# A change to a kernel

A Trainium2 kernel in Tile for eight cores. Each change is traced through the code before it is run; then its result is given, and at the end why.

## The inputs

From the reference program:

~~~python
kernel_name = 'mk_prb_d1_jaxref_r8_0222c1'
~~~

The reference program's inputs, by name, type and shape, before any split over the cores:

~~~text
L0_attn_q_input: bfloat16 [4, 512, 256]
L0_attn_Wq: bfloat16 [256, 256]
L0_attn_bq: bfloat16 [256]
L0_attn_Wk: bfloat16 [16, 256]
L0_attn_bk: bfloat16 [16]
L0_attn_Wv: bfloat16 [16, 256]
L0_attn_bv: bfloat16 [16]
L0_attn_Wo: bfloat16 [256, 256]
L0_attn_bo: bfloat16 [256]
L0_ffn_w_router: bfloat16 [256, 32]
L0_ffn_corr_bias: bfloat16 [32]
L0_ffn_gate_w: bfloat16 [32, 256, 176]
L0_ffn_up_w: bfloat16 [32, 256, 176]
L0_ffn_down_w: bfloat16 [32, 176, 256]
L0_ffn_sh_gate_w: bfloat16 [256, 352]
L0_ffn_sh_up_w: bfloat16 [256, 352]
L0_ffn_sh_down_w: bfloat16 [352, 256]
~~~

## The kernel

This version passes the check below. Lines that stand in the diff are not repeated here, as marked.

~~~python
import concourse.bass as bass
import concourse.tile as tile
from concourse import mybir
from concourse.masks import make_identity
BF = mybir.dt.bfloat16
F32 = mybir.dt.float32
ALU = mybir.AluOpType
ACT = mybir.ActivationFunctionType
AX = mybir.AxisListType
T = 512
NT = 4
D = 256
E = 32
# ... lines 14 to 24 stand in the diff
        "L0_attn_q_input": (b, None, None),
        "L0_attn_Wq": ("hbm", None),
        "L0_attn_bq": ("hbm",),
        "L0_attn_Wo": (None, "hbm"),
        "L0_ffn_gate_w": ("hbm", None, None),
        "L0_ffn_up_w": ("hbm", None, None),
        "L0_ffn_down_w": ("hbm", None, None),
        "L0_ffn_sh_gate_w": (None, "hbm"),
        "L0_ffn_sh_up_w": (None, "hbm"),
        "L0_ffn_sh_down_w": ("hbm", None),
    }
def kernel(tc, ins, outs):
# ... lines 37 to 70 stand in the diff
        nc.vector.memset(bq_r[:], 0.0)
# ... lines 72 to 109 stand in the diff
                                compare_op=ALU.is_gt, fill=0.0)
        nmask = cp.tile([128, 128], F32, name="nmask")
# ... lines 112 to 260 stand in the diff
            s, j = h // 4, h % 4
            o = po.tile([128, NT, 17], F32, name="o_ps", tag="o")
            loc = {}
            for blocks in ((0,), (1, 3), (2,)):
                t = pa.tile([128, T], F32, name="st_ps", tag="at")
                c0 = 0
# ... lines 267 to 273 stand in the diff
                nc.scalar.activation(out=p[:, 0:c0], in_=t[:, 0:c0], func=ACT.Exp)
                for sb in blocks:
                    c = loc[sb][1]
                    nc.gpsimd.tensor_tensor(out=p[:, c : c + 128], in0=p[:, c : c + 128], in1=umask[:], op=ALU.mult)
            for n in range(NT):
                for sb in range(n + 1):
                    p, c = loc[sb]
                    c += (n - sb) * 128
                    nc.tensor.matmul(o[:, n, :], lhsT=p[:, c : c + 128], rhs=v1[:, sb, :], start=(sb == 0), stop=(sb == n))
            den = kp.tile([128, NT], F32, name="den")
            nc.vector.tensor_scalar(out=den[:], in0=o[:, :, 16], scalar1=1e-37, scalar2=None, op0=ALU.max)
# ... lines 285 to 308 stand in the diff
            nc.tensor.transpose(t[:, n * 128 : (n + 1) * 128], at[:, n, :], ident[:])
        nc.vector.tensor_copy(out=atT[:].rearrange("p n t -> p (n t)"), in_=t[:])
        po_sb = ap.tile([128, NT, D], BF, name="po_sb")
        every = ap.tile([128, NT, 8, D], BF, name="every")
        fin = ap.tile([128, NT, 4, D], BF, name="fin")
        out_r = out[:, :, :].rearrange("b (n p) d -> n p b d", p=128)
        with tc.collective(replica_groups=ALL8, shared_outs=[every[:]], sems=4) as cc:
            for n in range(NT):
                ts = slice(n * 128, (n + 1) * 128)
                y = pg.tile([128, D], F32, name="y_ps", tag="gu")
                nc.tensor.matmul(y[:], lhsT=atT[:, n, :], rhs=woT[:], start=True, stop=False)
                for jt in range(JT):
                    r = 128 if jt < JT - 1 else 48
                    nc.tensor.matmul(y[:], lhsT=hT[0:r, jt, ts], rhs=dw[0:r, jt, :], start=False, stop=(jt == JT - 1))
                nc.vector.scalar_tensor_tensor(out=po_sb[:, n, :], in0=xb[:, n, :], scalar=0.5, in1=y[:], op0=ALU.mult, op1=ALU.add)
                cc.remote_dma_broadcast_einops(every[:, n, :, :], po_sb[:, n, :], remote_sem=cc.sems[n], repeat="R p f -> S p R f")
            for n in range(NT):
                cc.wait_inc(cc.sems[n], 16, acquire=[every[:, n, :, :]])
                ev = every[:, n, :, :].rearrange("p (b two) d -> p b two d", two=2)
                nc.vector.tensor_tensor(out=fin[:, n, :, :], in0=ev[:, :, 0, :], in1=ev[:, :, 1, :], op=ALU.add)
                nc.sync.dma_start(out=out_r[n], in_=fin[:, n, :, :])
~~~

## The check

Each version is built for the chip and then run in the instruction-level simulator with its race detector on. The run must end, and the outputs must be finite and agree with the reference within bounds. A version can fail by a data race, a semaphore race, a deadlock, NaN or inf, wrong values, a read of memory that it has not written, or a refusal by the build. The simulator fills memory that was never written with NaN and refuses most reads of bytes that still belong to an earlier tile. Tile gives a tile its slot at its first write; tiles of one tag take their slots in the order in which the code first writes them, while other ready work may be reordered; a deadlock over slots is found when the kernel is built.

## Change 1, to the kernel above

~~~diff
--- before.py
+++ after.py
@@ -14,11 +14,12 @@
 EL = 16
 M = 176
 NH = 8
-HD = 16
-ROWS = EL * M
-JR = ROWS // 128
+JG = 11
+JR = 2 * JG
 JT = JR + 2
+SAFE2 = 4900.0
 ALL8 = [list(range(8))]
+PE, DVE, ACTE, POOL = (mybir.EngineType.PE, mybir.EngineType.DVE, mybir.EngineType.Activation, mybir.EngineType.Pool)
 def input_shard_spec():
     b = ("core_a", "core_b")
     return {
@@ -37,34 +38,62 @@
     nc = tc.nc
     out = outs[0]
     x_d = ins["L0_attn_q_input"]
-    half = nc.sync.partition_id() % 2
-    c_scr = nc.dram_tensor("c_scr", [E * 11, T], BF)
     with (
         tc.sbuf_pool(name="const", bufs=1) as cp,
         tc.sbuf_pool(name="wts", bufs=1) as wp,
         tc.sbuf_pool(name="act", bufs=1) as ap,
         tc.sbuf_pool(name="small", bufs=1) as sp,
         tc.sbuf_pool(name="work", bufs=4) as kp,
-        tc.psum_pool(name="ps_gu", bufs=5) as pg,
-        tc.psum_pool(name="ps_at", bufs=2) as pa,
+        tc.psum_pool(name="ps_gu", bufs=4) as pg,
+        tc.psum_pool(name="ps_at", bufs=3) as pa,
         tc.psum_pool(name="ps_o", bufs=1) as po,
     ):
         x_sb = ap.tile([128, NT, D], BF, name="x_sb")
         xr = x_d[0, :, :].rearrange("(n p) d -> p n d", p=128)
         nc.sync.dma_start(out=x_sb[:, 0:2, :], in_=xr[:, 0:2, :])
         nc.scalar.dma_start(out=x_sb[:, 2:4, :], in_=xr[:, 2:4, :])
-        wr = wp.tile([128, 2, E], BF, name="wr")
-        wr_src = ins["L0_ffn_w_router"][:, :].rearrange("(k p) e -> p k e", p=128)
-        nc.gpsimd.dma_start(out=wr[:], in_=wr_src)
-        cbias = wp.tile([128, E], BF, name="cbias")
-        nc.gpsimd.dma_start(out=cbias[:], in_=ins["L0_ffn_corr_bias"][:].partition_broadcast(128))
         wq_sb = wp.tile([128, D], BF, name="wq_sb")
         nc.scalar.dma_start(out=wq_sb[:], in_=ins["L0_attn_Wq"][:, :])
         wkv_sb = wp.tile([32, D], BF, name="wkv_sb")
         nc.gpsimd.dma_start(out=wkv_sb[0:16, :], in_=ins["L0_attn_Wk"][:, :])
         nc.gpsimd.dma_start(out=wkv_sb[16:32, :], in_=ins["L0_attn_Wv"][:, :])
+        wr = wp.tile([128, 2, E], BF, name="wr")
+        nc.sync.dma_start(out=wr[:], in_=ins["L0_ffn_w_router"][:, :].rearrange("(p k) e -> p k e", k=2))
+        bqs = wp.tile([1, 128], BF, name="bqs")
+        bks = wp.tile([1, 16], BF, name="bks")
+        bvs = wp.tile([1, 16], BF, name="bvs")
+        nc.gpsimd.dma_start(out=bqs[:], in_=ins["L0_attn_bq"][:].unsqueeze(0))
+        nc.gpsimd.dma_start(out=bks[:], in_=ins["L0_attn_bk"][:].unsqueeze(0))
+        nc.gpsimd.dma_start(out=bvs[:], in_=ins["L0_attn_bv"][:].unsqueeze(0))
+        gw = wp.tile([128, EL + 1, 2, M], BF, name="gw")
+        uw = wp.tile([128, EL + 1, 2, M], BF, name="uw")
+        dw = wp.tile([128, JT, D], BF, name="dw")
+        nc.sync.dma_start(out=gw[:, EL, :, :], in_=ins["L0_ffn_sh_gate_w"][:, :].rearrange("(p k) m -> p k m", k=2))
+        nc.sync.dma_start(out=uw[:, EL, :, :], in_=ins["L0_ffn_sh_up_w"][:, :].rearrange("(p k) m -> p k m", k=2))
+        for e0 in (0, 4, 8, 12):
+            for w, nm in ((gw, "L0_ffn_gate_w"), (uw, "L0_ffn_up_w")):
+                nc.sync.dma_start(out=w[:, e0 : e0 + 4, :, :], in_=ins[nm][e0 : e0 + 4, :, :].rearrange("e (p k) m -> p e k m", k=2))
+        cbias = wp.tile([128, E], BF, name="cbias")
+        nc.gpsimd.dma_start(out=cbias[:], in_=ins["L0_ffn_corr_bias"][:].partition_broadcast(128))
         wo_sb = wp.tile([128, 2, 128], BF, name="wo_sb")
         nc.gpsimd.dma_start(out=wo_sb[:], in_=ins["L0_attn_Wo"][:, :].rearrange("(n p) h -> p n h", p=128))
+        bo_b = wp.tile([128, D], BF, name="bo_b")
+        nc.gpsimd.dma_start(out=bo_b[:], in_=ins["L0_attn_bo"][:].partition_broadcast(128))
+        for g in range(2):
+            for q in range(8):
+                nc.sync.dma_start(out=dw[q * 16 : (q + 1) * 16, g * JG : (g + 1) * JG, :],
+                                  in_=ins["L0_ffn_down_w"][g * 8 + q, :, :].rearrange("(j r) h -> r j h", r=16))
+        nc.sync.dma_start(out=dw[:, JR, :], in_=ins["L0_ffn_sh_down_w"][0:128, :])
+        nc.sync.dma_start(out=dw[0:48, JR + 1, :], in_=ins["L0_ffn_sh_down_w"][128:176, :])
+        pid = nc.gpsimd.partition_id()
+        e_lo = (pid % 2) * EL
+        ident = cp.tile([128, 128], BF, name="ident")
+        make_identity(nc, ident[:])
+        ones = cp.tile([128, T], BF, name="ones")
+        nc.vector.memset(ones[:], 1.0)
+        eps = sp.tile([128, 1], F32, name="eps")
+        nc.vector.memset(eps[:], 1e-5)
+        nc.scalar.preload_act_table_set("natural_log_exp_and_others")
         bq_r = wp.tile([1, 2, 4, 32], BF, name="bq_r")
         bk_r = wp.tile([1, 4, 32], BF, name="bk_r")
         bv_r = wp.tile([1, 17], BF, name="bv_r")
@@ -72,38 +101,14 @@
         nc.vector.memset(bk_r[:], 0.0)
         nc.vector.memset(bk_r[:, :, 16:17], 1.0)
         nc.vector.memset(bv_r[:], 1.0)
-        bqs = wp.tile([1, 128], BF, name="bqs")
-        bks = wp.tile([1, 16], BF, name="bks")
-        bvs = wp.tile([1, 16], BF, name="bvs")
-        nc.gpsimd.dma_start(out=bqs[:], in_=ins["L0_attn_bq"][:].unsqueeze(0))
-        nc.gpsimd.dma_start(out=bks[:], in_=ins["L0_attn_bk"][:].unsqueeze(0))
-        nc.gpsimd.dma_start(out=bvs[:], in_=ins["L0_attn_bv"][:].unsqueeze(0))
-        nc.gpsimd.tensor_copy(out=bq_r[:, :, :, 0:16], in_=bqs[:].rearrange("o (s j d) -> o s j d", s=2, j=4))
-        for j in range(4):
-            nc.gpsimd.tensor_copy(out=bk_r[:, j, 0:16], in_=bks[:])
-        nc.gpsimd.tensor_copy(out=bv_r[:, 0:16], in_=bvs[:])
-        bo_b = wp.tile([128, D], BF, name="bo_b")
-        nc.gpsimd.dma_start(out=bo_b[:], in_=ins["L0_attn_bo"][:].partition_broadcast(128))
-        NCOL = JT * 128 - 80
-        gw = wp.tile([128, 2, NCOL], BF, name="gw")
-        uw = wp.tile([128, 2, NCOL], BF, name="uw")
-        dw = wp.tile([128, JT, D], BF, name="dw")
-        for e0, e1 in ((0, 3), (3, 8), (8, 12), (12, 16)):
-            for k in range(2):
-                for w, nm in ((gw, "L0_ffn_gate_w"), (uw, "L0_ffn_up_w")):
-                    nc.sync.dma_start(
-                        out=w[:, k, e0 * M : e1 * M].rearrange("p (e m) -> p e m", m=M),
-                        in_=ins[nm][e0:e1, k * 128 : (k + 1) * 128, :].rearrange("e p m -> p e m"),
-                    )
-        nc.sync.dma_start(out=gw[:, :, ROWS:NCOL], in_=ins["L0_ffn_sh_gate_w"][:, :].rearrange("(k p) m -> p k m", p=128))
-        nc.sync.dma_start(out=uw[:, :, ROWS:NCOL], in_=ins["L0_ffn_sh_up_w"][:, :].rearrange("(k p) m -> p k m", p=128))
-        nc.sync.dma_start(out=dw[:, 0:JR, :], in_=ins["L0_ffn_down_w"][:, :, :].rearrange("e m h -> (e m) h").rearrange("(j p) h -> p j h", p=128))
-        nc.sync.dma_start(out=dw[:, JR, :], in_=ins["L0_ffn_sh_down_w"][0:128, :])
-        nc.sync.dma_start(out=dw[0:48, JR + 1, :], in_=ins["L0_ffn_sh_down_w"][128:176, :])
-        ident = cp.tile([128, 128], BF, name="ident")
-        make_identity(nc, ident[:])
-        ones = cp.tile([128, T], BF, name="ones")
-        nc.vector.memset(ones[:], 1.0)
+        wqT = wp.tile([128, 2, 2, 4, 32], BF, name="wqT")
+        wkT = wp.tile([128, 2, 4, 32], BF, name="wkT")
+        wvT = wp.tile([128, 2, 17], BF, name="wvT")
+        kz = ap.tile([128, 4, T], BF, name="kz")
+        nc.vector.memset(wqT[:], 0.0)
+        nc.vector.memset(wkT[:], 0.0)
+        nc.vector.memset(wvT[:], 0.0)
+        nc.vector.memset(kz[:], 0.0)
         umask = cp.tile([128, 128], BF, name="umask")
         nc.gpsimd.memset(umask[:], 1.0)
         nc.gpsimd.affine_select(out=umask[:], in_=umask[:], pattern=[[1, 128]], base=0, channel_multiplier=-1,
@@ -112,149 +117,162 @@
         nc.gpsimd.memset(nmask[:], 0.0)
         nc.gpsimd.affine_select(out=nmask[:], in_=nmask[:], pattern=[[-1, 128]], base=0, channel_multiplier=1,
                                 compare_op=ALU.is_gt, fill=-1e30)
-        nc.gpsimd.memset(nmask[0:1, 0:1], 0.0)
-        wqT = wp.tile([128, 2, 2, 4, 32], BF, name="wqT")
-        nc.gpsimd.memset(wqT[:], 0.0)
-        wkT = wp.tile([128, 2, 4, 32], BF, name="wkT")
-        nc.gpsimd.memset(wkT[:], 0.0)
-        wvT = wp.tile([128, 2, 17], BF, name="wvT")
-        nc.gpsimd.memset(wvT[:], 0.0)
+        warm = pg.tile([128, T], F32, name="warm", tag="gu")
+        for i in range(10):
+            nc.tensor.matmul(warm[:], lhsT=ones[:, 0:128], rhs=ones[:], start=True, stop=True)
         woT = wp.tile([128, D], BF, name="woT")
-        for k in range(2):
-            t = pa.tile([128, 512], BF, name="tp", tag="at")
-            nc.tensor.transpose(t[:, 0:128], wq_sb[:, k * 128 : (k + 1) * 128], ident[:])
-            nc.tensor.transpose(t[:, 128:160], wkv_sb[:, k * 128 : (k + 1) * 128], ident[0:32, 0:32])
-            nc.tensor.transpose(t[:, 256:384], wo_sb[:, k, :], ident[:])
-            nc.vector.tensor_copy(out=wqT[:, k, :, :, 0:16], in_=t[:, 0:128].rearrange("p (s j d) -> p s j d", s=2, j=4))
-            nc.vector.tensor_copy(out=wkT[:, k, :, 0:16], in_=t[:, 128:144].unsqueeze(1).broadcast_to([128, 4, 16]))
-            nc.vector.tensor_copy(out=wvT[:, k, 0:16], in_=t[:, 144:160])
-            nc.vector.tensor_copy(out=woT[:, k * 128 : (k + 1) * 128], in_=t[:, 256:384])
+        def prep_qkv():
+            for k in range(2):
+                t = pa.tile([128, 160], BF, name="tp", tag="at")
+                nc.tensor.transpose(t[:, 0:128], wq_sb[:, k::2], ident[:])
+                nc.tensor.transpose(t[:, 128:160], wkv_sb[:, k::2], ident[0:32, 0:32])
+                nc.vector.tensor_copy(out=wqT[:, k, :, :, 0:16], in_=t[:, 0:128].rearrange("p (s j d) -> p s j d", s=2, j=4))
+                nc.vector.tensor_copy(out=wkT[:, k, :, 0:16], in_=t[:, 128:144].unsqueeze(1).broadcast_to([128, 4, 16]))
+                nc.vector.tensor_copy(out=wvT[:, k, 0:16], in_=t[:, 144:160])
+        def prep_wo():
+            t = pa.tile([128, D], BF, name="tpo", tag="at")
+            for k in range(2):
+                nc.tensor.transpose(t[:, k * 128 : (k + 1) * 128], wo_sb[:, k, :], ident[:])
+            nc.scalar.copy(out=woT[:], in_=t[:])
         stats = sp.tile([128, NT, 6], F32, name="stats")
         mv = sp.tile([128, NT, 2], F32, name="mv")
         rstd = sp.tile([128, NT], F32, name="rstd")
         xn = ap.tile([128, NT, D], BF, name="xn")
         xnT = ap.tile([128, 2, T], BF, name="xnT")
         xT = ap.tile([128, 2, T], BF, name="xT")
-        eps = sp.tile([128, 1], F32, name="eps")
-        nc.vector.memset(eps[:], 1e-5)
-        nc.scalar.preload_act_table_set("natural_log_exp_and_others")
-        for n in range(NT):
-            nc.vector.bn_stats(out=stats[:, n, :], in_=x_sb[:, n, :])
-            nc.vector.bn_aggr(out=mv[:, n, :], in_=stats[:, n, :])
-            nc.scalar.activation(out=rstd[:, n : n + 1], in_=mv[:, n, 1:2], func=ACT.Ln, bias=eps[:])
-            nc.scalar.activation(out=rstd[:, n : n + 1], in_=rstd[:, n : n + 1], func=ACT.Exp, scale=-0.5)
-            nc.vector.tensor_scalar(out=xn[:, n, :], in0=x_sb[:, n, :], scalar1=mv[:, n, 0:1], scalar2=rstd[:, n : n + 1],
-                                    op0=ALU.subtract, op1=ALU.mult)
-            sl = slice(n * 128, (n + 1) * 128)
-            t = pg.tile([128, 2, 128], BF, name="xtp", tag="gu")
-            for k in range(2):
-                nc.tensor.transpose(t[:, k, :], x_sb[:, n, k * 128 : (k + 1) * 128], ident[:])
-            nc.scalar.copy(out=xT[:, :, sl], in_=t[:])
-            t = pg.tile([128, 2, 128], BF, name="xntp", tag="gu")
-            for k in range(2):
-                nc.tensor.transpose(t[:, k, :], xn[:, n, k * 128 : (k + 1) * 128], ident[:])
-            nc.vector.tensor_copy(out=xnT[:, :, sl], in_=t[:])
-        xb = ap.tile([128, NT, D], F32, name="xb")
-        for n in range(NT):
-            nc.gpsimd.tensor_tensor(out=xb[:, n, :], in0=x_sb[:, n, :], in1=bo_b[:], op=ALU.add)
-        lg = pa.tile([128, NT + 1, E], F32, name="lg", tag="at")
-        for k in range(2):
-            nc.tensor.matmul(lg[:, NT, :], lhsT=ones[:, 0:128], rhs=wr[:, k, :], start=(k == 0), stop=(k == 1))
-        for n in range(NT):
-            for k in range(2):
-                nc.tensor.matmul(lg[:, n, :], lhsT=xT[:, k, n * 128 : (n + 1) * 128], rhs=wr[:, k, :], start=(k == 0), stop=(k == 1))
-        r1 = sp.tile([128, NT, E], F32, name="r1")
-        sc = sp.tile([128, NT, E], F32, name="sc")
-        sfc = sp.tile([128, NT, E], F32, name="sfc")
-        csb = sp.tile([128, E], F32, name="csb")
-        nc.vector.tensor_copy(out=csb[:], in_=lg[:, NT, :])
-        nc.vector.tensor_tensor(out=r1[:], in0=csb[:].unsqueeze(1).broadcast_to([128, NT, E]),
-                                in1=mv[:, :, 0:1].broadcast_to([128, NT, E]), op=ALU.mult)
-        nc.vector.tensor_tensor(out=r1[:], in0=lg[:, 0:NT, :], in1=r1[:], op=ALU.subtract)
-        nc.vector.tensor_tensor(out=r1[:], in0=r1[:], in1=rstd[:].unsqueeze(2).broadcast_to([128, NT, E]), op=ALU.mult)
-        nc.scalar.activation(out=sc[:], in_=r1[:], func=ACT.Exp, scale=-1.0)
-        nc.vector.tensor_scalar(out=sc[:], in0=sc[:], scalar1=1.0, scalar2=None, op0=ALU.add)
-        nc.vector.reciprocal(out=sc[:], in_=sc[:])
-        nc.vector.tensor_tensor(out=sfc[:], in0=sc[:], in1=cbias[:].unsqueeze(1).broadcast_to([128, NT, E]), op=ALU.add)
-        v4 = sfc[:].rearrange("p n (g a b) -> p (n g) a b", a=2, b=2)
-        mx = sp.tile([128, NT * 8, 2], F32, name="mx")
-        mn = sp.tile([128, NT * 8, 2], F32, name="mn")
-        gs = sp.tile([128, NT * 8], F32, name="gs")
-        nc.vector.tensor_tensor(out=mx[:], in0=v4[:, :, :, 0], in1=v4[:, :, :, 1], op=ALU.max)
-        nc.vector.tensor_tensor(out=mn[:], in0=v4[:, :, :, 0], in1=v4[:, :, :, 1], op=ALU.min)
-        nc.vector.tensor_tensor(out=mn[:], in0=mx[:], in1=mn[:], op=ALU.add)
-        nc.vector.tensor_tensor(out=gs[:], in0=mx[:, :, 0], in1=mx[:, :, 1], op=ALU.add)
-        nc.vector.tensor_tensor(out=mn[:, :, 0], in0=mn[:, :, 0], in1=mn[:, :, 1], op=ALU.max)
-        nc.vector.tensor_tensor(out=gs[:], in0=gs[:], in1=mn[:, :, 0], op=ALU.max)
-        t8 = sp.tile([128, NT, 8], F32, name="t8")
-        for n in range(NT):
-            nc.vector.max(out=t8[:, n, :], in_=gs[:, n * 8 : (n + 1) * 8])
-        pen = sp.tile([128, NT, 8], F32, name="pen")
-        gs3 = gs[:].rearrange("p (n g) -> p n g", g=8)
-        nc.vector.tensor_tensor(out=pen[:], in0=gs3, in1=t8[:, :, 3:4].broadcast_to([128, NT, 8]), op=ALU.is_lt)
-        msk = sp.tile([128, NT, E], F32, name="msk")
-        nc.vector.scalar_tensor_tensor(
-            out=msk[:].rearrange("p n (g a) -> p (n g) a", a=4),
-            in0=pen[:].rearrange("p n g -> p (n g)").unsqueeze(2).broadcast_to([128, NT * 8, 4]), scalar=-1e30,
-            in1=sfc[:].rearrange("p n (g a) -> p (n g) a", a=4), op0=ALU.mult, op1=ALU.add)
-        t8b = sp.tile([128, NT, 8], F32, name="t8b")
-        for n in range(NT):
-            nc.vector.max(out=t8b[:, n, :], in_=msk[:, n, :])
-        nc.vector.tensor_tensor(out=msk[:], in0=msk[:], in1=t8b[:, :, 5:6].broadcast_to([128, NT, E]), op=ALU.is_ge)
-        cmb = sp.tile([128, NT, E], BF, name="cmb")
-        nc.vector.tensor_tensor(out=cmb[:], in0=msk[:], in1=sc[:], op=ALU.mult)
-        ct_ps = pa.tile([E, T], BF, name="ct_ps", tag="at")
-        for n in range(NT):
-            nc.tensor.transpose(ct_ps[:, n * 128 : (n + 1) * 128], cmb[:, n, :], ident[:])
-        cT = sp.tile([E, T], BF, name="cT")
-        nc.vector.tensor_copy(out=cT[:], in_=ct_ps[:])
-        nc.sync.dma_start(out=c_scr[:, :].rearrange("(e r) t -> e r t", r=11), in_=cT[:].unsqueeze(1).broadcast_to([E, 11, T]))
-        cB = ap.tile([128, JR, T], BF, name="cB")
-        mine = c_scr[bass.ds(half * (EL * 11), EL * 11), :].rearrange("(j q) t -> q j t", q=8)
-        for q in range(8):
-            nc.sync.dma_start(out=cB[q * 16 : (q + 1) * 16, :, :],
-                              in_=mine[q : q + 1, :, :].broadcast_to([16, JR, T]))
+        for m in range(2):
+            for n in (2 * m, 2 * m + 1):
+                nc.vector.bn_stats(out=stats[:, n, :], in_=x_sb[:, n, :])
+                nc.vector.bn_aggr(out=mv[:, n, :], in_=stats[:, n, :])
+            r2 = rstd[:, 2 * m : 2 * m + 2]
+            nc.scalar.activation(out=r2, in_=mv[:, 2 * m : 2 * m + 2, 1], func=ACT.Ln, bias=eps[:])
+            nc.scalar.activation(out=r2, in_=r2, func=ACT.Exp, scale=-0.5)
+            for n in (2 * m, 2 * m + 1):
+                nc.vector.tensor_scalar(out=xn[:, n, :], in0=x_sb[:, n, :], scalar1=mv[:, n, 0:1], scalar2=rstd[:, n : n + 1],
+                                        op0=ALU.subtract, op1=ALU.mult)
+                t = pg.tile([128, 2, 128], BF, name="xntp", tag="gu")
+                for k in range(2):
+                    nc.tensor.transpose(t[:, k, :], xn[:, n, k::2], ident[:])
+                (nc.vector.tensor_copy if n % 2 else nc.scalar.copy)(out=xnT[:, :, n * 128 : (n + 1) * 128], in_=t[:])
+        prep_qkv()
         qT = ap.tile([128, 2, T], BF, name="qT")
-        for s in range(2):
-            t = pa.tile([128, T], F32, name="q_ps", tag="at")
-            for k in range(2):
-                nc.tensor.matmul(t[:], lhsT=wqT[:, k, s, :, :].rearrange("p j d -> p (j d)"), rhs=xnT[:, k, :], start=(k == 0), stop=False)
-            nc.tensor.matmul(t[:], lhsT=bq_r[:, s, :, :].rearrange("o j d -> o (j d)"), rhs=ones[0:1, :], start=False, stop=True)
-            nc.vector.tensor_scalar(out=qT[:, s, :], in0=t[:], scalar1=0.25, scalar2=None, op0=ALU.mult)
-        kz = ap.tile([128, 4, T], BF, name="kz")
-        nc.gpsimd.memset(kz[:], 0.0)
-        t = pa.tile([128, T], F32, name="k_ps", tag="at")
-        for k in range(2):
-            nc.tensor.matmul(t[:], lhsT=wkT[:, k, :, :].rearrange("p j d -> p (j d)"), rhs=xnT[:, k, :], start=(k == 0), stop=False)
-        nc.tensor.matmul(t[:], lhsT=bk_r[:].rearrange("o j d -> o (j d)"), rhs=ones[0:1, :], start=False, stop=True)
-        for j in range(4):
-            nc.scalar.copy(out=kz[32 * j : 32 * j + 32, j, :], in_=t[32 * j : 32 * j + 32, :])
+        sq = ap.tile([128, 3, T], BF, name="sq")
         v1 = ap.tile([128, NT, 17], BF, name="v1")
-        t = pa.tile([128, NT, 17], F32, name="v_ps", tag="at")
-        for n in range(NT):
-            for k in range(2):
-                nc.tensor.matmul(t[:, n, :], lhsT=xnT[:, k, n * 128 : (n + 1) * 128], rhs=wvT[:, k, :], start=(k == 0), stop=False)
-            nc.tensor.matmul(t[:, n, :], lhsT=ones[0:1, 0:128], rhs=bv_r[:], start=False, stop=True)
-        nc.vector.tensor_copy(out=v1[:], in_=t[:])
+        def proj():
+            nc.tensor.matmul
+            t = pa.tile([128, T], F32, name="k_ps", tag="at")
+            for k in range(2):
+                nc.tensor.matmul(t[:], lhsT=wkT[:, k, :, :].rearrange("p j d -> p (j d)"), rhs=xnT[:, k, :], start=(k == 0), stop=False)
+            nc.tensor.matmul(t[:], lhsT=bk_r[:].rearrange("o j d -> o (j d)"), rhs=ones[0:1, :], start=False, stop=True)
+            for j in range(4):
+                nc.scalar.copy(out=kz[32 * j : 32 * j + 32, j, :], in_=t[32 * j : 32 * j + 32, :])
+            nc.scalar.activation(out=sq[:, 2, :], in_=t[:], func=ACT.Square)
+            for s in range(2):
+                t = pa.tile([128, T], F32, name="q_ps", tag="at")
+                for k in range(2):
+                    nc.tensor.matmul(t[:], lhsT=wqT[:, k, s, :, :].rearrange("p j d -> p (j d)"), rhs=xnT[:, k, :], start=(k == 0), stop=False)
+                nc.tensor.matmul(t[:], lhsT=bq_r[:, s, :, :].rearrange("o j d -> o (j d)"), rhs=ones[0:1, :], start=False, stop=True)
+                nc.vector.tensor_scalar(out=qT[:, s, :], in0=t[:], scalar1=0.25, scalar2=None, op0=ALU.mult)
+                nc.scalar.activation(out=sq[:, s, :], in_=t[:], func=ACT.Square, scale=0.25)
+            t = pa.tile([128, NT, 17], F32, name="v_ps", tag="at")
+            for n in range(NT):
+                for k in range(2):
+                    nc.tensor.matmul(t[:, n, :], lhsT=xnT[:, k, n * 128 : (n + 1) * 128], rhs=wvT[:, k, :], start=(k == 0), stop=False)
+                nc.tensor.matmul(t[:, n, :], lhsT=ones[0:1, 0:128], rhs=bv_r[:], start=False, stop=True)
+            nc.vector.tensor_copy(out=v1[:], in_=t[:])
+        flag = sp.tile([128, 1], mybir.dt.int32, name="flag")
+        def bound():
+            qn = pa.tile([128, T], F32, name="qn_ps", tag="at")
+            nc.tensor.matmul(qn[:], lhsT=ones[:, 0:128], rhs=sq[:, 0, :], start=True, stop=False)
+            nc.tensor.matmul(qn[:], lhsT=ones[:, 0:128], rhs=sq[:, 1, :], start=False, stop=True)
+            kn = pa.tile([128, T], F32, name="kn_ps", tag="at")
+            nc.tensor.matmul(kn[:], lhsT=ones[:, 0:128], rhs=sq[:, 2, :], start=True, stop=True)
+            b2 = sp.tile([128, 3], F32, name="b2")
+            nc.vector.tensor_reduce(out=b2[:, 0:1], in_=qn[:], axis=AX.X, op=ALU.max)
+            nc.vector.tensor_reduce(out=b2[:, 1:2], in_=kn[:], axis=AX.X, op=ALU.max)
+            nc.vector.tensor_tensor(out=b2[:, 2:3], in0=b2[:, 0:1], in1=b2[:, 1:2], op=ALU.mult)
+            nc.vector.tensor_scalar(out=flag[:], in0=b2[:, 2:3], scalar1=4.0 * SAFE2, scalar2=None, op0=ALU.is_gt)
         mpad = ap.tile([128, NT, 2, 4, 32], BF, name="mpad")
-        nc.gpsimd.memset(mpad[:], 0.0)
         mrow = sp.tile([128, NT, NH], F32, name="mrow")
-        for n in range(NT):
-            w = (n + 1) * 128
-            for h in range(NH):
-                s, j = h // 4, h % 4
-                t = pa.tile([128, T], F32, name="s_ps", tag="at")
-                nc.tensor.matmul(t[:, 0:w], lhsT=qT[:, s, n * 128 : (n + 1) * 128], rhs=kz[:, j, 0:w], start=True, stop=True)
-                nc.vector.tensor_tensor(out=t[:, w - 128 : w], in0=t[:, w - 128 : w], in1=nmask[:], op=ALU.add) if n == 0 else \
+        def row_max():
+            nc.vector.memset(mpad[:], 0.0)
+            for n in range(NT):
+                w = (n + 1) * 128
+                for h in range(NH):
+                    s, j = h // 4, h % 4
+                    t = pa.tile([128, T], F32, name="s_ps", tag="at")
+                    nc.tensor.matmul(t[:, 0:w], lhsT=qT[:, s, n * 128 : (n + 1) * 128], rhs=kz[:, j, 0:w], start=True, stop=True)
                     nc.vector.tensor_tensor(out=t[:, w - 128 : w], in0=t[:, w - 128 : w], in1=nmask[:], op=ALU.add)
-                nc.vector.tensor_reduce(out=mrow[:, n, h : h + 1], in_=t[:, 0:w], axis=AX.X, op=ALU.max, negate=True)
-            nc.vector.tensor_copy(out=mpad[:, n, :, :, 16:17], in_=mrow[:, n, :].rearrange("p (s j) -> p s j", s=2).unsqueeze(3))
-        qm = ap.tile([128, 2, T], BF, name="qm")
-        for s in range(2):
-            t = pa.tile([128, T], BF, name="m_ps", tag="at")
-            for n in range(NT):
-                nc.tensor.transpose(t[:, n * 128 : (n + 1) * 128], mpad[:, n, s, :, :].rearrange("p j d -> p (j d)"), ident[:])
-            nc.vector.tensor_tensor(out=qm[:, s, :], in0=qT[:, s, :], in1=t[:], op=ALU.add)
+                    nc.vector.tensor_reduce(out=mrow[:, n, h : h + 1], in_=t[:, 0:w], axis=AX.X, op=ALU.max, negate=True)
+                if n == 0:
+                    nc.vector.memset(mrow[0:1, 0, :], 0.0)
+                nc.vector.tensor_copy(out=mpad[:, n, :, :, 16:17], in_=mrow[:, n, :].rearrange("p (s j) -> p s j", s=2).unsqueeze(3))
+            for s in range(2):
+                t = pa.tile([128, T], BF, name="m_ps", tag="at")
+                for n in range(NT):
+                    nc.tensor.transpose(t[:, n * 128 : (n + 1) * 128], mpad[:, n, s, :, :].rearrange("p j d -> p (j d)"), ident[:])
+                nc.vector.tensor_tensor(out=qT[:, s, :], in0=qT[:, s, :], in1=t[:], op=ALU.add)
+        cB = ap.tile([128, 2, T], BF, name="cB")
+        def router():
+            for n in range(NT):
+                t = pa.tile([128, 2, 128], BF, name="xtp", tag="at")
+                for k in range(2):
+                    nc.tensor.transpose(t[:, k, :], x_sb[:, n, k::2], ident[:])
+                nc.scalar.copy(out=xT[:, :, n * 128 : (n + 1) * 128], in_=t[:])
+            lg = pa.tile([128, NT + 1, E], F32, name="lg", tag="at")
+            for k in range(2):
+                nc.tensor.matmul(lg[:, NT, :], lhsT=ones[:, 0:128], rhs=wr[:, k, :], start=(k == 0), stop=(k == 1))
+            for n in range(NT):
+                for k in range(2):
+                    nc.tensor.matmul(lg[:, n, :], lhsT=xT[:, k, n * 128 : (n + 1) * 128], rhs=wr[:, k, :], start=(k == 0), stop=(k == 1))
+            r1 = sp.tile([128, NT, E], F32, name="r1")
+            sc = sp.tile([128, NT, E], F32, name="sc")
+            sfc = sp.tile([128, NT, E], F32, name="sfc")
+            csb = sp.tile([128, E], F32, name="csb")
+            nc.vector.tensor_copy(out=csb[:], in_=lg[:, NT, :])
+            nc.vector.tensor_tensor(out=r1[:], in0=csb[:].unsqueeze(1).broadcast_to([128, NT, E]),
+                                    in1=mv[:, :, 0:1].broadcast_to([128, NT, E]), op=ALU.mult)
+            nc.vector.tensor_tensor(out=r1[:], in0=lg[:, 0:NT, :], in1=r1[:], op=ALU.subtract)
+            nc.vector.tensor_tensor(out=r1[:], in0=r1[:], in1=rstd[:].unsqueeze(2).broadcast_to([128, NT, E]), op=ALU.mult)
+            nc.scalar.activation(out=sc[:], in_=r1[:], func=ACT.Exp, scale=-1.0)
+            nc.vector.tensor_scalar(out=sc[:], in0=sc[:], scalar1=1.0, scalar2=None, op0=ALU.add)
+            nc.vector.reciprocal(out=sc[:], in_=sc[:])
+            nc.vector.tensor_tensor(out=sfc[:], in0=sc[:], in1=cbias[:].unsqueeze(1).broadcast_to([128, NT, E]), op=ALU.add)
+            v4 = sfc[:].rearrange("p n (g a b) -> p (n g) a b", a=2, b=2)
+            mx = sp.tile([128, NT * 8, 2], F32, name="mx")
+            mn = sp.tile([128, NT * 8, 2], F32, name="mn")
+            gs = sp.tile([128, NT * 8], F32, name="gs")
+            nc.vector.tensor_tensor(out=mx[:], in0=v4[:, :, :, 0], in1=v4[:, :, :, 1], op=ALU.max)
+            nc.vector.tensor_tensor(out=mn[:], in0=v4[:, :, :, 0], in1=v4[:, :, :, 1], op=ALU.min)
+            nc.vector.tensor_tensor(out=mn[:], in0=mx[:], in1=mn[:], op=ALU.add)
+            nc.vector.tensor_tensor(out=gs[:], in0=mx[:, :, 0], in1=mx[:, :, 1], op=ALU.add)
+            nc.vector.tensor_tensor(out=mn[:, :, 0], in0=mn[:, :, 0], in1=mn[:, :, 1], op=ALU.max)
+            nc.vector.tensor_tensor(out=gs[:], in0=gs[:], in1=mn[:, :, 0], op=ALU.max)
+            t8 = sp.tile([128, NT, 8], F32, name="t8")
+            for n in range(NT):
+                nc.vector.max(out=t8[:, n, :], in_=gs[:, n * 8 : (n + 1) * 8])
+            pen = sp.tile([128, NT, 8], F32, name="pen")
+            gs3 = gs[:].rearrange("p (n g) -> p n g", g=8)
+            nc.vector.tensor_tensor(out=pen[:], in0=gs3, in1=t8[:, :, 3:4].broadcast_to([128, NT, 8]), op=ALU.is_lt)
+            msk = sp.tile([128, NT, E], F32, name="msk")
+            nc.vector.scalar_tensor_tensor(
+                out=msk[:].rearrange("p n (g a) -> p (n g) a", a=4),
+                in0=pen[:].rearrange("p n g -> p (n g)").unsqueeze(2).broadcast_to([128, NT * 8, 4]), scalar=-1e30,
+                in1=sfc[:].rearrange("p n (g a) -> p (n g) a", a=4), op0=ALU.mult, op1=ALU.add)
+            t8b = sp.tile([128, NT, 8], F32, name="t8b")
+            for n in range(NT):
+                nc.vector.max(out=t8b[:, n, :], in_=msk[:, n, :])
+            nc.vector.tensor_tensor(out=msk[:], in0=msk[:], in1=t8b[:, :, 5:6].broadcast_to([128, NT, E]), op=ALU.is_ge)
+            cmb = sp.tile([128, NT, EL], BF, name="cmb")
+            nc.gpsimd.tensor_tensor(out=cmb[:], in0=msk[:, :, bass.ds(e_lo, EL)], in1=sc[:, :, bass.ds(e_lo, EL)], op=ALU.mult)
+            cx = sp.tile([128, NT, EL, 16], BF, name="cx")
+            nc.gpsimd.tensor_copy(out=cx[:], in_=cmb[:].unsqueeze(3).broadcast_to([128, NT, EL, 16]))
+            for g in range(2):
+                t = pa.tile([128, T], BF, name="cb_ps", tag="at")
+                for n in range(NT):
+                    nc.tensor.transpose(t[:, n * 128 : (n + 1) * 128],
+                                        cx[:, n, g * 8 : (g + 1) * 8, :].rearrange("p e r -> p (e r)"), ident[:])
+                nc.scalar.copy(out=cB[:, g, :], in_=t[:])
         at = ap.tile([128, NT, 128], BF, name="at")
         hT = ap.tile([128, JT, T], BF, name="hT")
         def head(h):
@@ -267,7 +285,7 @@
                 p = kp.tile([128, T], BF, name="pT", tag=f"pT{blocks[0]}", bufs=2)
                 for sb in blocks:
                     w = T - 128 * sb
-                    nc.tensor.matmul(t[:, c0 : c0 + w], lhsT=kz[:, j, sb * 128 : (sb + 1) * 128], rhs=qm[:, s, sb * 128 : T],
+                    nc.tensor.matmul(t[:, c0 : c0 + w], lhsT=kz[:, j, sb * 128 : (sb + 1) * 128], rhs=qT[:, s, sb * 128 : T],
                                      start=True, stop=True)
                     loc[sb] = (p, c0)
                     c0 += w
@@ -285,24 +303,47 @@
             nc.vector.reciprocal(out=den[:], in_=den[:])
             nc.vector.tensor_tensor(out=at[:, :, h * 16 : (h + 1) * 16], in0=o[:, :, 0:16],
                                     in1=den[:].unsqueeze(2).broadcast_to([128, NT, 16]), op=ALU.mult)
+        def cols(w, jt, k):
+            if jt < JR:
+                g, j = divmod(jt, JG)
+                return w[:, g * 8 : (g + 1) * 8, k, j * 16 : (j + 1) * 16]
+            return w[:, EL, k, 0:128] if jt == JR else w[:, EL, k, 128:176]
         def rows(jt):
             r = 128 if jt < JT - 1 else 48
-            c = slice(jt * 128, jt * 128 + r)
             g = pg.tile([128, T], F32, name="g_ps", tag="gu")
             for k in range(2):
-                nc.tensor.matmul(g[0:r, :], lhsT=gw[:, k, c], rhs=xnT[:, k, :], start=(k == 0), stop=(k == 1))
+                nc.tensor.matmul(g[0:r, :], lhsT=cols(gw, jt, k), rhs=xnT[:, k, :], start=(k == 0), stop=(k == 1))
             u = pg.tile([128, T], F32, name="u_ps", tag="gu")
             for k in range(2):
-                nc.tensor.matmul(u[0:r, :], lhsT=uw[:, k, c], rhs=xnT[:, k, :], start=(k == 0), stop=(k == 1))
+                nc.tensor.matmul(u[0:r, :], lhsT=cols(uw, jt, k), rhs=xnT[:, k, :], start=(k == 0), stop=(k == 1))
             sg = kp.tile([128, T], BF, name="sg")
             nc.scalar.activation(out=sg[0:r, :], in_=g[0:r, :], func=ACT.Silu)
             nc.vector.tensor_tensor(out=hT[0:r, jt, :], in0=u[0:r, :], in1=sg[0:r, :], op=ALU.mult)
-            if jt < JR:
-                nc.gpsimd.tensor_tensor(out=hT[:, jt, :], in0=hT[:, jt, :], in1=cB[:, jt, :], op=ALU.mult)
+        def weigh(j0, j1):
+            n = j1 - j0
+            nc.vector.tensor_tensor(out=hT[:, j0:j1, :], in0=hT[:, j0:j1, :],
+                                    in1=cB[:, j0 // JG, :].unsqueeze(1).broadcast_to([128, n, T]), op=ALU.mult)
+        for dst, src in ((bq_r[:, :, :, 0:16], bqs[:].rearrange("o (s j d) -> o s j d", s=2, j=4)),
+                         (bk_r[:, :, 0:16], bks[:].unsqueeze(1).broadcast_to([1, 4, 16])), (bv_r[:, 0:16], bvs[:])):
+            nc.gpsimd.tensor_copy(out=dst, in_=src)
+        proj()
+        bound()
+        router()
+        unsafe = nc.values_load(flag[0:1, 0:1], engines=(PE, DVE), min_val=0, max_val=1)
+        with tc.If(unsafe > 0):
+            row_max()
         for h in range(NH):
             head(h)
-        for jt in range(JT):
+        rows(JR)
+        rows(JR + 1)
+        for jt in range(JR):
             rows(jt)
+            if jt % JG == 4 or jt % JG == 10:
+                weigh(jt - (4 if jt % JG == 4 else 5), jt + 1)
+        prep_wo()
+        xb = ap.tile([128, NT, D], F32, name="xb")
+        for n in range(NT):
+            nc.gpsimd.tensor_tensor(out=xb[:, n, :], in0=x_sb[:, n, :], in1=bo_b[:], op=ALU.add)
         atT = ap.tile([128, NT, 128], BF, name="atT")
         t = pa.tile([128, T], BF, name="at_ps", tag="at")
         for n in range(NT):
~~~

### Trace

1. Hunks in order.
- Constants: `HD` and `ROWS` go; `JG = 11`, `JR = 22`, `SAFE2` and engine names come.
- Pools: `ps_gu` 5→4, `ps_at` 2→3, `ps_o` 1. `c_scr` and `half` go.
- Loads: weights are viewed as `(p k)`; `gw`, `uw` become `[128, 17, 2, 176]`; `dw` is loaded per expert; `pid`, `e_lo` sit on gpsimd.
- Setup: `kz`, `wqT`, `wkT`, `wvT` are cleared on vector; a `warm` tile takes tag `gu`.
- Bodies become functions: `prep_qkv`, `prep_wo`, `proj`, `bound`, `row_max`, `router`. `cB` shrinks to `[128, 2, T]`.
- `head` reads `qT`, not `qm`. `rows` uses `cols`; `weigh` multiplies by `cB`. `row_max` runs under `tc.If`. `xb` and `woT` are made late.

2. Stale names. Do `HD`, `ROWS`, `NCOL`, `half`, `c_scr` or `qm` survive? The tail uses `JT`, `JR`, `atT`, `woT`, `hT`, `dw`, `xb`, all defined. The old `qm` reader is changed to `qT`. The bare `nc.tensor.matmul` in `proj` is an attribute lookup and issues nothing.

3. Contraction order. `xn[:, n, k::2]` transposed puts feature 2p+k on partition p of `xnT[:, k, :]`. `gw`, `uw` and the shared slot use `(p k)`, k=2, so row 2p+k sits at `[p, ., k]`. `wr` is the same, and `xT` uses `x_sb[:, n, k::2]`. `wq_sb[:, k::2]` and `wkv_sb[:, k::2]` transpose to the same order. All six agree.

4. Hidden order. `cols(w, 0, k)` takes experts 0..7, m 0..15; column q*16+r is expert q, m=r. At jt=13, `divmod` gives g=1, j=2: experts 8..15, m 32..47. At jt=21, j=10: m 160..175. `dw[q*16+r, g*11+j]` holds row j*16+r of expert g*8+q. These match. For jt=22 the shared columns 0..127 meet `dw[:, 22]`; jt=23 uses 48 rows, and only `dw[0:48, 23]` and `hT[0:48, 23]` are read, both written.

5. Is the 3-D `lhsT` legal? `[128, 8, 16]` has partitions in dim 0 with element steps 352 and 1 along the partition, 128 columns in all. The Trainium skill describes an operand as one start and step/count pairs, partitions from dim 0 alone; this fits. Elsewhere the code flattens before a matmul, but there the dims merge. Whether the builder wants a flat `lhsT` is not shown; the hardware form is legal.

6. Combine weights. `e_lo = (pid % 2) * 16` is a gpsimd value and its only users are `nc.gpsimd.tensor_tensor` operands, both in SBUF. Slices 0..15 or 16..31 stay inside E=32. `cx` repeats each expert 16 times; `cx[:, n, g*8:(g+1)*8, :]` flattens to 128 columns, so partition e*16+r of `cB[:, g, :]` is expert g*8+e, as in step 4. Pool's `cmb` then `cx` keep each partition on its own core, so the core-to-core staleness hazard does not arise.

7. `weigh` ranges. jt=4: `weigh(0, 5)`; jt=10: `weigh(5, 11)`; jt=15: 15%11=4, `weigh(11, 16)`; jt=21: `weigh(16, 22)`. `j0 // JG` gives 0, 0, 1, 1. Each of the 22 rows is scaled once, after `rows(jt)` wrote it, and 22 and 23 are not scaled, as in the old `if jt < JR`.

8. Dropping the maximum. `sq` sums give qn = Σ over all heads of |q|², kn = 4(|k|²+1) since `bk_r` row 16 is 1. The product bounds 4·s², so `4.0 * SAFE2` means |s| ≤ 70 apart from bf16 rounding. exp(70) ≈ 2.5e30 is finite in bf16 and in fp32 sums of 512; exp(−70) ≈ 4e-31 stays far above 1e-37. Row 16 of `qT` is 0 when unshifted. Query 0 has all keys masked: o=0, den=1e-37, result 0. No NaN.

9. The unsafe branch. Query 0 would get 1e30 from `nmask`, but `nc.vector.memset(mrow[0:1, 0, :], 0.0)` clears it. `mpad` is memset whole before use. `qT += t` then shifts row 16. Masked entries can still overflow before `umask` if scores spread beyond about 88; that needs extreme inputs.

10. `tc.If` and registers. `row_max` issues only `nc.vector` and `nc.tensor`, and `values_load` names PE and DVE. `flag` is int32 from `is_gt`, 0 or 1, in range. Does a slot block inside? `s_ps` takes `at` slots after `cb_ps`, released by ACT copies that sit before the branch and do not depend on it. Tiles made within are released by DVE there. Nothing inside waits on work after the branch. How Tile emits a branch for only two engines is not visible.

11. PSUM. 4+3+1 = 8 banks, exactly the limit. `qn_ps` and `kn_ps` live together need two of three. `g_ps` and `u_ps` need two of four. `warm` is written, never read, and frees after ten matmuls. `q_ps` is read by both vector and scalar: reads on one bank collide on the chip, but Tile serializes any same-bank pair of engines within a tensor. Transposes write runs of 128, 32 or 256 bf16, even and 4-byte aligned. `lg` and `v_ps` groups are closed one after another, so a later `start` harms no open sum.

12. Partial writes. `kz` is wholly memset, then ACT fills diagonal blocks starting at partitions 0, 32, 64, 96. `bq_r`, `bk_r`, `bv_r` are memset before the Pool copies at the end; `proj()` follows these. `xb` and `woT` are written before `y`. `cbias` and `wr` load before `router`. `cB` is written in `router`, read in `weigh`.

13. Space. `gw` and `uw` stay 11,968 bytes per partition each; `cB` falls from 22,528 to 2,048; `sq` adds 3,072 and `cx` 2,048. No growth overall.

14. Weighing. No index, order or value fault stands. The riskiest new access is the conditional rewrite of `qT` under `tc.If`, closed by `engines=(PE, DVE)` matching the engines `row_max` uses and by the bound of 70 when skipped. Remaining doubt lies in builder acceptance of the two-engine branch and the 3-D `lhsT`. The forecast is a pass; a build refusal would be the next likeliest end.

Verdict before the run: it passes the check (chance of passing: 73 in 100).

### Result

The version was refused by the build.

~~~text
AssertionError: matmul: the stationary operand (lhsT) lowers to [[5984, 128], [352, 8], [1, 16]], which must be a [K, M] pattern with exactly one free dimension (got 3 dims including the partition dim); slice or rearrange lhsT so its free dims merge (the compiler back end: "RHS AP can only have one free dimension")
~~~

## Trying a fix

Outside the DoubleRow modes, the build refuses a matmul whose stationary operand still has two free dimensions after merging. In [[5984, 128], [352, 8], [1, 16]], 5984 is 17*2*176, the row of `gw` or `uw`; 352 is one expert's 2*176 elements; 1 is the step over 16 hidden columns. The new return in `cols`, `w[:, g * 8 : (g + 1) * 8, k, j * 16 : (j + 1) * 16]`, makes this pattern. Its dims cannot merge, since 16 steps of 1 end at 16, not 352. Both matmul pairs in `rows` use it. A repair must supply 128 evenly spaced columns in expert-major order, matching `dw` and `cB`. Packing each slice into a small tile keeps the new loads and the two-plane weighing. The shared slices have one free dimension already, and so do the other printed stationary operands.

~~~diff
--- before.py
+++ after.py
@@ -304,17 +304,24 @@
             nc.vector.tensor_tensor(out=at[:, :, h * 16 : (h + 1) * 16], in0=o[:, :, 0:16],
                                     in1=den[:].unsqueeze(2).broadcast_to([128, NT, 16]), op=ALU.mult)
-        def cols(w, jt, k):
+        def cols(w, jt, tag):
             if jt < JR:
                 g, j = divmod(jt, JG)
-                return w[:, g * 8 : (g + 1) * 8, k, j * 16 : (j + 1) * 16]
-            return w[:, EL, k, 0:128] if jt == JR else w[:, EL, k, 128:176]
+                c = kp.tile([128, 2, 128], BF, name="wcols", tag=tag)
+                for k in range(2):
+                    nc.gpsimd.tensor_copy(out=c[:, k, :].rearrange("p (e r) -> p e r", r=16),
+                                          in_=w[:, g * 8 : (g + 1) * 8, k, j * 16 : (j + 1) * 16])
+                return [c[:, k, :] for k in range(2)]
+            m0, m1 = (0, 128) if jt == JR else (128, 176)
+            return [w[:, EL, k, m0:m1] for k in range(2)]
         def rows(jt):
             r = 128 if jt < JT - 1 else 48
+            gc = cols(gw, jt, "gcols")
+            uc = cols(uw, jt, "ucols")
             g = pg.tile([128, T], F32, name="g_ps", tag="gu")
             for k in range(2):
-                nc.tensor.matmul(g[0:r, :], lhsT=cols(gw, jt, k), rhs=xnT[:, k, :], start=(k == 0), stop=(k == 1))
+                nc.tensor.matmul(g[0:r, :], lhsT=gc[k], rhs=xnT[:, k, :], start=(k == 0), stop=(k == 1))
             u = pg.tile([128, T], F32, name="u_ps", tag="gu")
             for k in range(2):
-                nc.tensor.matmul(u[0:r, :], lhsT=cols(uw, jt, k), rhs=xnT[:, k, :], start=(k == 0), stop=(k == 1))
+                nc.tensor.matmul(u[0:r, :], lhsT=uc[k], rhs=xnT[:, k, :], start=(k == 0), stop=(k == 1))
             sg = kp.tile([128, T], BF, name="sg")
             nc.scalar.activation(out=sg[0:r, :], in_=g[0:r, :], func=ACT.Silu)
~~~

Each packed plane is 128 contiguous bf16 columns, with column q*16+r still expert q, so the numbers stay paired with `dw` and `cB`. The two new tags take 2*4*512 = 4096 bytes per partition, and their slots free after the matmuls that read them, which wait for no later packed tile, so no wait closes a cycle. Pool reads and writes SBUF on the same partitions. The remaining risk is what the refusal hid: the branch over two engines, the register-held slice on Pool, or a value fault. Chance of passing: 72 in 100.

The patched version passed the check.

The run confirms that packing each slice to one free dim satisfies the build, and the build also accepted the branch and the Pool slice. The run does not show which way the branch went, so it does not show that `row_max` ran. It was not run on a chip. For the check the patch cures the fault. It gives up feeding the routed experts' columns of `gw` and `uw` straight to the matmuls: 88 Pool copies now precede the products that read them. Another place to mend is the loads, which could store the columns already packed.

## Why change 1 failed

The rule is that a matmul's `lhsT`, outside the DoubleRow modes, must have exactly one free dimension, counted after merging. It comes from the build's message. The SBUF page of the Trainium skill describes an operand in general as several step/count pairs, and that is no leave for the builder's stationary operand. Before the change these lines were safe because `gw[:, k, c]` and `uw[:, k, c]` were plain slices of adjacent columns, across expert borders too.

On a chip. The build refuses this version, so no program exists and nothing reaches a chip.

The trace in hindsight. Step 5 found the operand and went wrong. It wrote that the pattern "fits" and that "the hardware form is legal", taking the SBUF page's general operand description as permission for the stationary operand, while admitting that the builder's demand "is not shown". The printed code held the hint: `wqT`, `wkT` and `bq_r` are each flattened to one free dim before being passed as `lhsT`, and the replaced code sliced `gw[:, k, c]`, also one. Step 5 noted that the flattened dims merge, but drew no consequence for its own steps of 352 and 1. Step 14 named a build refusal, over the two-engine branch or the 3-D `lhsT`, as next likeliest, but the verdict gave a pass 73 in 100. The patched version keeps the two-engine branch and passes, so that half of the doubt was unfounded.

Step 11 is loose: no transpose writes a run of 256; each instruction writes 128 or 32 columns. The index arithmetic in steps 3, 4, 6 and 7 and the byte counts in step 13 recount correctly. The trace claimed no second fault, and the run of the patched version showed none.

To carry over. When a change makes the `lhsT` of a matmul outside the DoubleRow modes a multi-dim slice, write out its step/count pairs and check that the free dims merge into one: outer step equal to inner count times inner step.
